# A change to a kernel

A Trainium2 kernel in raw Bass. Each change is traced through the code before it is run; then its result is given, and at the end why.

## The inputs

The reference program's inputs, by name, type and shape:

~~~text
dense_ctx: float32 [2048, 16]
ids: int32 [2048, 32]
tbl_0: float32 [125000, 32]
tbl_1: float32 [1000, 32]
tbl_2: float32 [1000, 32]
tbl_3: float32 [12500, 32]
tbl_4: float32 [1000, 32]
tbl_5: float32 [1000, 32]
tbl_6: float32 [1250, 32]
tbl_7: float32 [1250, 32]
tbl_8: float32 [1250, 32]
tbl_9: float32 [125000, 32]
tbl_10: float32 [12500, 32]
tbl_11: float32 [125000, 32]
tbl_12: float32 [12500, 32]
tbl_13: float32 [12500, 32]
tbl_14: float32 [1250, 32]
tbl_15: float32 [1250, 32]
tbl_16: float32 [1000, 32]
tbl_17: float32 [125000, 32]
tbl_18: float32 [125000, 32]
tbl_19: float32 [12500, 32]
tbl_20: float32 [1250, 32]
tbl_21: float32 [1250, 32]
tbl_22: float32 [1000, 32]
tbl_23: float32 [1250, 32]
tbl_24: float32 [125000, 32]
tbl_25: float32 [125000, 32]
tbl_26: float32 [12500, 32]
tbl_27: float32 [1250, 32]
tbl_28: float32 [1000, 32]
tbl_29: float32 [1250, 32]
tbl_30: float32 [1000, 32]
tbl_31: float32 [1000, 32]
W_top1: float32 [145, 512]
b_top1: float32 [512]
W_top2: float32 [512, 256]
b_top2: float32 [256]
W_top3: float32 [256, 1]
L0_rec_W0: float32 [128, 1024]
L0_rec_b0: float32 [128]
L0_rec_W1: float32 [128, 2048]
L0_rec_b1: float32 [128]
L0_rec_W2: float32 [1, 2048]
L0_rec_b2: float32 [1]
~~~

## The kernel

This version passes the check below. Parts that the changes do not touch are left out, as marked.

~~~python
import concourse.bass as bass
from concourse import mybir
from contextlib import ExitStack
def build(nc, dense_ctx, ids, tables, W_top1, b_top1, W_top2, b_top2, W_top3,
          W0, b0, W1, b1, W2, b2, out):
    f32 = mybir.dt.float32
    f32r = mybir.dt.float32r
    i32 = mybir.dt.int32
    ALU = mybir.AluOpType
    ACT = mybir.ActivationFunctionType
    AX = mybir.AxisListType
    BATCH, F = ids.shape
    D = tables[0].shape[1]
    ND = dense_ctx.shape[1]
    O = W0.shape[0]
    H = O // 2
    P = 128
    NBLK = BATCH // P
    DS = 8
    SPB = D // DS
    NSUP = NBLK * SPB
    W = DS * P
    HW = W // 2
    QW = W // 4
    OFF = (0, 0, F // 2, F // 2)
    FAR = (3, 7, 11, 15)
    NX, NH = 4, 4
    TURN = 4
# ... lines 29 to 31 left out
    L0 = [0, None, 1, 2, 3]
    N0, N1 = len(L0), len(L1)
    STEP = N1 + N0
    PLAIN, CUT = 0, 1
    CUTS = (1, 3, 6, 9, 12, 15)
    FOLD = N1 + L0.index(None)
    KIND = [CUT if p in CUTS or p == FOLD else PLAIN for p in range(STEP)]
    RING = [4, 4]
    NRAW = 2
    assert all(SPB * KIND.count(k) % RING[k] == 0 for k in (PLAIN, CUT))
    assert SPB * KIND.count(CUT) % NRAW == 0
    GRP = 2
    PE_IN, DVE_IN, HI_IN = 4, 6, 6
    AFTER = {PE_IN: [0], PE_IN + 1: [1]}
    def runs(n, f):
        start = 0
        for p in range(1, n + 1):
            if p == n or any(b != a + 1 for a, b in zip(f(p - 1), f(p))):
                yield start, p - start
                start = p
    def x_row(i, p):
        b, r = divmod(p, 32)
        return (r + OFF[b] + (FAR[b] if i is None else i)) % F
    def PIECES(t):
        k = TURN * t
        return [(0, k, P - 16), (P - 16, P - 16 + k, 16 - k), (P - k, 0, k)]
    NPIECES = 3 * (NH - 1)
    NARR = 1 + 3 + sum(1 for i in L0 if i is not None for b in range(4) for _ in
                       runs(32, lambda r: (x_row(i, 32 * b + r), x_row(None, 32 * b + r)))) \
        + sum(1 for i, t in L1 for _ in runs(P, lambda p: (x_row(i, p), (p + TURN * t) % H)))
    ctx = ExitStack()
    with ctx:
        def sb(name, shape, dt=f32):
            return ctx.enter_context(nc.sbuf_tensor(name, shape, dt))
        def ps(name, shape):
            return ctx.enter_context(nc.psum_tensor(name, shape, f32))
        def sem(name):
            return ctx.enter_context(nc.semaphore(name))
# ... lines 70 to 74 left out
        dense_work = sb("dense_work", [P, 32])
        xs = sb("xs", [P, 2, NX, W])
        y_arr = sb("y_arr", [P, W])
        xm = sb("xm", [P, W])
        xq = sb("xq", [P, 4, QW])
        hs = sb("hs", [P, 2, NH, W])
        plain = sb("plain", [P, RING[PLAIN], W])
        raw = sb("raw", [P, NRAW, W])
        high = sb("high", [P, RING[CUT], W], f32r)
        low = sb("low", [P, RING[CUT], W], f32r)
# ... lines 85 to 89 left out
        acc2 = sb("acc2", [P, QW])
        zs = sb("zs", [P, BATCH])
        zsx = sb("zsx", [64, BATCH])
        NPL, NCU = KIND.count(PLAIN), KIND.count(CUT)
        w_plain = sb("w_plain", [P, NPL, O])
        w_high = sb("w_high", [P, NCU, O], f32r)
        w_low = sb("w_low", [P, NCU, O], f32r)
        w2q = sb("w2q", [P, 2, P])
        wt1a = sb("wt1a", [P, T1])
        wt1b = sb("wt1b", [64, T1])
        wt2 = sb("wt2", [P, M1, T2])
# ... lines 101 to 104 left out
        bt1 = sb("bt1", [P, M1])
        bt2 = sb("bt2", [P, M2])
        ident = sb("ident", [P, P])
        sel4 = sb("sel4", [P, 4])
        stage = hs[:, :, :, :].rearrange("p a b c -> p (a b c)")
        w0s = stage[:, 0:F * F]
        w1s = stage[:, F * F:F * F + H * F]
        w1p = stage[:, F * F + H * F:F * F + 2 * H * F]
        w0p = stage[:, F * F + 2 * H * F:F * F + 2 * H * F + N0 * P]
        h1 = stage[:, 0:M1 * HW].rearrange("p (m c) -> p m c", m=M1)
        h2 = stage[:, M1 * HW:(M1 + M2) * HW].rearrange("p (m c) -> p m c", m=M2)
        y_xm = [(y_arr[:, :], xm[:, :]), (hs[:, 1, NH - 2, :], hs[:, 1, NH - 1, :])]
        y = stage[0:1, (M1 + M2) * HW:(M1 + M2) * HW + BATCH]
        Z0 = ps("Z0", [P, W])
        Z1 = ps("Z1", [P, W])
        TP = ps("TP", [P, 2 * HW])
        G = ps("G", [P, HW])
        S = ps("S", [P, HW])
# ... lines 123 to 126 left out
        const_ready = sem("const_ready")
        ident_ready = sem("ident_ready")
        cleared = sem("cleared")
        pool_step = sem("pool_step")
        gathered = sem("gathered")
        pool_held = sem("pool_held")
        sp_held = sem("sp_held")
        e_ready = sem("e_ready")
        w_arranged = sem("w_arranged")
        w_turned = sem("w_turned")
        w_cut = sem("w_cut")
        w_ready = sem("w_ready")
# ... lines 139 to 144 left out
        low_done = sem("low_done")
# ... lines 146 to 148 left out
        y_in = [sem("y_in0"), sem("y_in1")]
# ... lines 150 to 168 left out
        y_out = sem("y_out")
        def count(kind, n, s, last, p):
            return n * (SPB * KIND.count(kind)) + fixed(kind, s, last, p)
        def fixed(kind, s, last, p):
            l0 = KIND[N1:].count(kind)
            return 2 * l0 + s * KIND.count(kind) + KIND[:p].count(kind) \
                - (l0 if last and s == SPB - 1 else 0)
        def window(s, last, into):
            yield from ((s, p) for p in range(into, STEP if more(s, last) else N1))
            if not (last and s == SPB - 1):
                yield from ((s + 1, p) for p in range(into))
        def more(s, last):
            return not (last and s + 2 >= SPB)
        def arrangement(sup):
            src = e_gather[:, :].rearrange("p (f d) -> p d f", d=D)[:, sup * DS:(sup + 1) * DS, :]
            dst = e_work[:, sup * DS:(sup + 1) * DS, :].rearrange("p d (h b r) -> p d h b r", h=2, b=2)
            for half, first, to, n in ((0, 0, 0, F), (1, F // 2, 0, F // 2), (1, 0, F // 2, F // 2)):
                yield (dst[:, :, half, :, to:to + n],
                       src[:, :, first:first + n].unsqueeze(2).to_broadcast([P, DS, 2, n]))
        block = ctx.enter_context(nc.Block())
        @block.sync
        def _(sp):
            sp.dma_start(ids_all[:, :].rearrange("p (n f) -> p n f", f=F),
                         ids.rearrange("(n p) f -> p n f", p=P)).then_inc(ids_in, 16)
            sp.dma_start(dense_all[:, :].rearrange("p (n f) -> p n f", f=ND),
                         dense_ctx.rearrange("(n p) f -> p n f", p=P)).then_inc(dense_in, 16)
            sp.dma_start(w0s, W0).then_inc(w_in, 16)
            sp.dma_start(w1s[0:H, :], W1[H:O, :]).then_inc(w_in, 16)
            sp.dma_start(w1s[H:O, :], W1[0:H, :]).then_inc(w_in, 16)
# ... lines 198 to 222 left out
            def wait(semaphore, value):
                sp.wait_ge(semaphore, value)
                sp.sem_inc(sp_held, 1)
            def spread_y(slot, m, used, y_dst, xm_dst):
                x0 = xs[:, slot, 0, :]
                wait(t_evac, m * GRP + GRP)
                used()
                for b in range(4):
                    src = 64 * (b // 2) + FAR[b]
                    sp.dma_start(y_dst[32 * b:32 * b + 32, :], x0[src:src + 32, :]).then_inc(y_in[slot], 16)
                for half in range(2):
                    sp.dma_start(xm_dst[64 * half:64 * half + 64, :],
                                 x0[64 - 64 * half:128 - 64 * half, :]).then_inc(y_in[slot], 16)
            def spread_x(slot, m, used):
                wait(t_evac, m * GRP + GRP)
                for i in range(1, NX):
                    used(i)
                    for b in range(4):
                        src = 64 * (b // 2) + i
                        sp.dma_start(xs[32 * b:32 * b + 32, slot, i, :],
                                     xs[src:src + 32, slot, 0, :]).then_inc(x_in[slot][i], 16)
            def spread_h(slot, m):
                wait(h_ready, m * 2 + 2)
                for t in range(1, NH):
                    for dst, src, n in PIECES(t):
                        sp.dma_start(hs[dst:dst + n, slot, t, :], hs[src:src + n, slot, 0, :])\
                            .then_inc(h_in[slot], 16)
            spread_y(0, 0, lambda: None, *y_xm[0])
            spread_x(0, 0, lambda i: None)
# ... lines 252 to 255 left out
            def one_block(n, last):
                for s in range(SPB):
                    if not more(s, last):
                        continue
                    def products(p):
                        wait(plain_done, count(PLAIN, n, s, last, p))
                        wait(raw_done, count(CUT, n, s, last, p))
                    spread_y(s % 2, n * SPB + (s + 2), lambda: products(0), *y_xm[0])
                    spread_x(s % 2, n * SPB + (s + 2), lambda i: products(NH * (i + 1)))
                    spread_h(s % 2, n * SPB + (s + 2))
# ... lines 266 to 271 left out
        NSMALL = (12 + 6) * 16
        READY = 3 * SPB + 1
        @block.gpsimd
        def _(pool):
            pool.sem_inc(r_free, 1)
            def held():
                pool.sem_inc(pool_held, 1)
            def gather(m, fields):
                held()
                for f in fields:
                    nc.gpsimd.indirect_dma_start(
                        e_gather[:, f * D:(f + 1) * D], None, tables[f],
                        bass.IndirectOffsetOnAxis(ids_cur[:, f:f + 1], 0)).then_inc(gathered, 16)
                pool.wait_ge(gathered, m * (16 * F) + 16 * (fields[-1] + 1))
# ... lines 286 to 297 left out
            def arrange(m):
                for sup in range(SPB):
                    for dst, src in arrangement(sup):
                        nc.gpsimd.tensor_copy(dst, src).then_inc(e_ready, 1)
                nc.gpsimd.tensor_copy(dense_work[:, 0:ND], dense_all[:, bass.ds(m * ND, ND)])\
                    .then_inc(e_ready, 1)
                pool.wait_ge(e_ready, m * READY + READY)
            def fetch_ids(m, at):
                nc.gpsimd.tensor_copy(ids_cur[:, :], ids_all[:, bass.ds(m * F, F)])\
                    .then_inc(pool_step, 1)
                at += 1
                pool.wait_ge(pool_step, at)
                return at
# ... lines 311 to 313 left out
            BEGUN = at
            lo, hi = slice(0, H), slice(H, O)
            def add_direct(rows, count, slot, m, s):
                dst, src = zs[rows, bass.ds(m * P, P)], dsum[rows, slot, :]
                held()
                if s == 0:
                    nc.gpsimd.tensor_copy(dst, src).then_inc(count, 1)
                else:
                    nc.gpsimd.tensor_tensor(dst, dst, src, ALU.add).then_inc(count, 1)
                pool.wait_ge(count, m * SPB + (s + 1))
            def add_both(n, s, last):
                pool.wait_ge(summed, n * SPB + (s + 3))
                add_direct(lo, zs_low, s % 2, n, s)
                if more(s, last):
                    add_direct(hi, zs_high, s % 2, n + (s + 2) // SPB, (s + 2) % SPB)
            def add_layer2(n, s):
# ... lines 330 to 338 left out
                if s == SPB - 1:
                    held()
                    nc.gpsimd.tensor_tensor(zsx[rows, bass.ds(n * P, P)], acc2[rows, 0:P],
                                            acc2[rows, P:2 * P], ALU.add).then_inc(zs_ready, 1)
                    pool.wait_ge(zs_ready, n + 1)
            BLOCK = 1
            SPREAD = {1: range(0, 8), 2: range(8, 20), 3: range(20, F)}
            def one_block(n, at, copy, fetch, last):
                for s in range(SPB):
                    if s == 1 and copy:
                        pool.wait_ge(t_done, n * (SPB * GRP) + SPB * GRP)
                        held()
                        arrange(n + 1)
                    if s == 1 and fetch:
                        at = fetch_ids(n + 2, at)
                    if fetch and s in SPREAD:
                        gather(n + 2, SPREAD[s])
                    add_both(n, s, last)
                    add_layer2(n, s)
                return at
# ... lines 359 to 364 left out
            one_block(NBLK - 1, at, False, False, True)
        @block.scalar
        def _(act):
            def evac_t(slot, q, gi, n_dense):
                act.wait_ge(t_done, gi + (q + 1))
                if q == 0 and n_dense is not None:
                    nc.scalar.activation(zsx[0:ND, bass.ds(n_dense * P, P)],
                                         S[32:32 + ND, QW:QW + P], ACT.Copy).then_inc(dense_ready, 1)
                for c in range(2):
                    rows = slice(32 * (2 * q + c), 32 * (2 * q + c) + 32)
                    nc.scalar.activation(xq[rows, slot, :],
                                         TP[rows, q * HW + c * QW:q * HW + (c + 1) * QW], ACT.Copy)
                half = slice(q * HW, (q + 1) * HW)
                nc.scalar.activation(xs[:, slot % 2, 0, half], TP[:, half], ACT.Copy)\
                    .then_inc(t_evac, 1)
            def evac_z0(slot, g, tiles, sums):
                act.wait_ge(used[KIND[-1]], tiles + RING[KIND[-1]])
                for part in range(2):
                    nc.scalar.activation(hs[part * H:(part + 1) * H, slot, 0, :], Z0[0:H, :], ACT.Relu,
                                         bias=b0c[0:H, :]).then_inc(h_ready, 1)
                if sums is not None:
                    act.wait_ge(summed, sums)
                nc.scalar.activation(direct[H:O, :], Z0[H:O, :], ACT.Relu,
                                     bias=b0c[H:O, :]).then_inc(d0_ready, 1)
            def high_part(n_before, fix):
                act.wait_ge(raw_done, n_before + (fix + 1))
                act.wait_ge(used[CUT], n_before + (fix + 1))
                nc.scalar.activation(high[:, fix % RING[CUT], :], raw[:, fix % NRAW, :], ACT.Copy)\
                    .then_inc(high_done, 1)
            def high_parts(n, last, tiles):
                for s, p in tiles:
                    if KIND[p] == CUT:
                        high_part(n * (SPB * KIND.count(CUT)), fixed(CUT, s, last, p))
            act.sem_inc(z1h_ready, 1)
            act.wait_ge(dense_in, 16)
            act.wait_ge(const_ready, 3)
            nc.scalar.activation(dense_work[:, 0:ND], dense_all[:, 0:ND], ACT.Copy).then_inc(e_ready, 1)
            act.wait_ge(small_in, NSMALL)
            act.wait_ge(cleared, 6)
            l0 = [KIND[N1:].count(k) for k in (PLAIN, CUT)]
            for g in range(2):
                for q in range(GRP):
                    evac_t(g, q, g * GRP, 0 if g == 0 else None)
            for g in range(2):
                for c in range(l0[CUT]):
                    high_part(0, g * l0[CUT] + c)
                evac_z0(g, g, (g + 1) * l0[KIND[-1]], 1 if g else None)
            high_parts(0, False, [(0, p) for p in range(HI_IN)])
            def one_block(n, last):
                for s in range(SPB):
                    g = n * SPB + s
                    tiles = list(window(s, last, HI_IN))
                    lead = HI_IN - PE_IN
                    for p in range(PE_IN, N1):
                        if tiles and (more(s, last) or p + lead < N1):
                            high_parts(n, last, [tiles.pop(0)])
                        for q in AFTER.get(p, []) if more(s, last) else []:
                            if q == 0:
                                for kind, done in ((PLAIN, plain_done), (CUT, raw_done)):
                                    act.wait_ge(done, count(kind, n, s, last, NH))
                            evac_t((s + 2) % 4, q, n * (SPB * GRP) + (s + 2) * GRP,
                                   n + 1 if s + 2 == SPB else None)
                    act.wait_ge(used[KIND[N1 - 1]],
                                count(KIND[N1 - 1], n, s, last, N1) + RING[KIND[N1 - 1]])
                    act.wait_ge(summed, n * SPB + (s + 2))
                    nc.scalar.activation(direct[0:H, :], Z1[0:H, :], ACT.Relu,
                                         bias=b1c[0:H, :]).then_inc(d1_ready, 1)
                    for half in range(2):
                        last_half = nc.scalar.activation(
                            z1h[half * H:(half + 1) * H, :], Z1[H:O, half * HW:(half + 1) * HW],
                            ACT.Relu, bias=b1c[H:O, :])
                    last_half.then_inc(z1h_ready, 1)
                    high_parts(n, last, tiles[:-lead] if more(s, last) else [])
                    if more(s, last):
                        evac_z0(s % 2, n * SPB + (s + 2), count(KIND[-1], n, s, last, STEP),
                                n * SPB + (s + 2))
                        tiles = tiles[-lead:]
                    high_parts(n, last, tiles)
                    act.wait_ge(s_done, g + 1)
                    act.wait_ge(r_free, g + 1)
                    nc.scalar.activation(r2[32:36, :], S[0:4, 0:QW], ACT.Relu,
                                         bias=b2c[:, :]).then_inc(r_ready, 1)
# ... lines 447 to 449 left out
            with act.Fori(0, BATCH // HW) as c:
# ... lines 451 to 459 left out
                act.wait_ge(top3_done, c + 1)
                nc.scalar.activation(y[:, bass.ds(c * HW, HW)], G[0:1, :], ACT.Copy).then_inc(y_ready, 1)
        @block.vector
        def _(dve):
            nc.vector.memset(zsx[:, :], 0.0).then_inc(cleared, 1)
            nc.vector.memset(sel4[:, :], 0.0).then_inc(cleared, 1)
            dve.wait_ge(cleared, 2)
            for q in range(4):
                nc.vector.memset(sel4[32 * q:32 * q + 32, q:q + 1], 1.0).then_inc(cleared, 1)
            dve.wait_ge(w_in, 3 * 16)
            narranged = 0
            nc.vector.memset(w0p, 0.0).then_inc(w_arranged, 1)
            dve.wait_ge(w_arranged, 1)
            narranged += 1
            def diagonal(w, a, b, n):
                at = a * F + b
                return w[:, at:at + (F + 1) * (n - 1) + 1:F + 1]
            for t, i in enumerate(L0):
                if i is None:
                    pieces = [(32 * b, F // 2, 0, F // 2) for b in range(3)]
                else:
                    pieces = [(p, n, x_row(i, p), x_row(None, p)) for b in range(4) for p, n in
                              ((32 * b + p, n) for p, n in
                               runs(32, lambda r: (x_row(i, 32 * b + r), x_row(None, 32 * b + r))))]
                for p, n, a, b in pieces:
                    dst = w0p[:, t * P + p:t * P + p + n]
                    if a == b:
                        nc.vector.tensor_copy(dst, diagonal(w0s, a, b, n)).then_inc(w_arranged, 1)
                    else:
                        nc.vector.tensor_tensor(dst, diagonal(w0s, a, b, n), diagonal(w0s, b, a, n),
                                                ALU.add).then_inc(w_arranged, 1)
            for tile, (i, t) in enumerate(L1):
                for p, n in runs(P, lambda p: (x_row(i, p), (p + TURN * t) % H)):
                    nc.vector.tensor_copy(w1p[:, tile * P + p:tile * P + p + n],
                                          diagonal(w1s, (p + TURN * t) % H, x_row(i, p), n))\
                        .then_inc(w_arranged, 1)
            dve.wait_ge(w_turned, 2)
            turned = [(Z1, TP)[p // 8][:, p % 8 * O:(p % 8 + 1) * O] for p in range(N1)] \
                + [Z0[:, t * O:(t + 1) * O] for t in range(N0)]
            at = [0, 0]
            parts = []
            for kind, src in zip(KIND, turned):
                if kind == PLAIN:
                    nc.vector.tensor_copy(w_plain[:, at[PLAIN], :], src).then_inc(w_ready, 1)
                else:
                    nc.vector.tensor_copy(w_high[:, at[CUT], :], src).then_inc(w_cut, 1)
                    parts.append(src)
                at[kind] += 1
            dve.wait_ge(w_cut, NCU)
            for k, src in enumerate(parts):
                nc.vector.tensor_tensor(w_low[:, k, :], src, w_high[:, k, :].bitcast(f32),
                                        ALU.subtract).then_inc(w_ready, 1)
            dve.wait_ge(w_ready, NPL + NCU)
            fold = KIND[:FOLD].count(CUT)
            nc.vector.tensor_copy(w_high[32:64, fold, :], w_low[32:64, fold, :].bitcast(f32))\
                .then_inc(w_ready, 1)
            dve.wait_ge(gathered, 16 * F)
            dve.wait_ge(e_ready, 1)
            for sup in range(SPB):
                for dst, src in arrangement(sup):
                    nc.vector.tensor_copy(dst, src).then_inc(e_ready, 1)
            waiting = []
            def low_part():
                for n_before, fix, fold in waiting:
                    dve.wait_ge(high_done, n_before + (fix + 1))
                    rows = slice(64, P) if fold else slice(0, P)
                    part = high[rows, fix % RING[CUT], :]
                    dst = part if fold else low[:, fix % RING[CUT], :]
                    nc.vector.tensor_tensor(dst, raw[rows, fix % NRAW, :], part.bitcast(f32),
                                            ALU.subtract).then_inc(low_done, 1)
                waiting.clear()
            def product(kind, n_before, fix, in0, in1, fold=False):
                if kind == PLAIN:
                    dve.wait_ge(used[PLAIN], n_before + (fix + 1))
                    nc.vector.tensor_tensor(plain[:, fix % RING[PLAIN], :], in0, in1, ALU.mult)\
                        .then_inc(plain_done, 1)
                    low_part()
                else:
                    nc.vector.tensor_tensor(raw[:, fix % NRAW, :], in0, in1, ALU.mult)\
                        .then_inc(raw_done, 1)
                    low_part()
                    waiting.append((n_before, fix, fold))
            def layer0(slot, t, n_before, fix, nth, y, xm):
                i = L0[t]
                if t == 0:
                    dve.wait_ge(y_in[slot], nth * (16 * 6) + 16 * 6)
                elif i is not None:
                    dve.wait_ge(x_in[slot][i], nth * (16 * 4) + 16 * 4)
                product(KIND[N1 + t], n_before, fix, xs[:, slot, i or 0, :],
                        xm if i is None else y, i is None)
            def sum_direct(rows, slot):
                nc.vector.tensor_reduce(dsum[rows, slot, :],
                                        direct[rows, :].rearrange("p (d b) -> p b d", b=P),
                                        AX.X, ALU.add).then_inc(summed, 1)
            def tiles_of(n, last, tiles):
                for s, p in tiles:
                    n_before, fix = n * (SPB * KIND.count(KIND[p])), fixed(KIND[p], s, last, p)
                    if p >= N1:
                        layer0(s % 2, p - N1, n_before, fix,
                               n * (SPB // 2) + (s + 2) // 2, *y_xm[0])
                        continue
                    if p == 0:
                        per = 16 * NPIECES
                        dve.wait_ge(h_in[s % 2], n * (per * SPB // 2) + per * (s // 2 + 1))
                    i, t = L1[p]
                    product(KIND[p], n_before, fix, xs[:, s % 2, i, :], hs[:, s % 2, t, :])
            for g in range(2):
                for t in range(N0):
                    kind = KIND[N1 + t]
                    layer0(g, t, 0, g * KIND[N1:].count(kind) + KIND[N1:N1 + t].count(kind), 0, *y_xm[g])
            dve.wait_ge(d0_ready, 1)
            sum_direct(slice(H, O), 0)
            tiles_of(0, False, [(0, p) for p in range(DVE_IN)])
            low_part()
            dve.wait_ge(d0_ready, 2)
            sum_direct(slice(H, O), 1)
            def one_block(n, last):
                for s in range(SPB):
                    tiles_of(n, last, window(s, last, DVE_IN))
                    low_part()
                    dve.wait_ge(g_done, n * SPB + (s + 1))
                    nc.vector.tensor_tensor(v2[:, :], G[:, 0:QW], xq[:, s, :], ALU.mult)\
                        .then_inc(v_done, 1)
                    dve.wait_ge(d1_ready, n * SPB + (s + 1))
                    if more(s, last):
                        dve.wait_ge(d0_ready, n * SPB + (s + 3))
                        dve.wait_ge(zs_high, n * SPB + (s + 1))
                        sum_direct(slice(0, O), s % 2)
                    else:
                        dve.wait_ge(zs_low, n * SPB + (s - 1))
                        sum_direct(slice(0, H), s % 2)
            with dve.Fori(0, NBLK - 1) as n:
# ... lines 592 to 594 left out
        def _(pe):
            for kind in (PLAIN, CUT):
                pe.sem_inc(used[kind], RING[kind])
            pe.wait_ge(ident_ready, 1)
            pe.wait_ge(w_arranged, NARR)
            for t in range(N0):
                last = nc.tensor.transpose(Z0[:, t * O:(t + 1) * O], w0p[:, t * P:(t + 1) * P],
                                           ident[:, :])
            last.then_inc(w_turned, 1)
# ... lines 604 to 608 left out
            def turn(s, q):
                if s == 0 and q == 0:
                    nc.tensor.matmul(S[32:64, QW:QW + P], dense_work[:, :], ident[:, :],
                                     start=True, stop=True)
                for e in range(4):
                    last = nc.tensor.transpose(TP[:, q * HW + e * P:q * HW + (e + 1) * P],
                                               e_work[:, DS * s + 4 * q + e, :], ident[:, :])
                last.then_inc(t_done, 1)
            def tile(n_before, fix, p):
                Z, first, end = (Z1, 0, N1) if p < N1 else (Z0, N1, STEP)
                kind = KIND[p]
                w = KIND[:p].count(kind)
                slot = fix % RING[kind]
                if kind == PLAIN:
                    passes = [(w_plain, plain, plain_done)]
                elif p == FOLD:
                    passes = [(w_high, high, low_done)]
                else:
                    passes = [(w_high, high, high_done), (w_low, high, None), (w_high, low, low_done)]
                for k, (wt, features, done) in enumerate(passes):
                    if done is not None:
                        pe.wait_ge(done, n_before + (fix + 1))
                    for b in range(2):
                        cols = slice(b * HW, (b + 1) * HW)
                        last = nc.tensor.matmul(Z[:, cols], wt[:, w, :], features[:, slot, cols],
                                                start=(p == first and k == 0),
                                                stop=(p == end - 1 and k == len(passes) - 1))
                last.then_inc(used[kind], 1)
            pe.wait_ge(w_ready, NPL + NCU + 1)
            for g in range(2):
                pe.wait_ge(e_ready, 1 + 3 * (g + 1))
                for q in range(GRP):
                    if g:
                        pe.wait_ge(t_evac, q + 1)
                    turn(g, q)
            pe.wait_ge(small_in, NSMALL)
            pe.wait_ge(cleared, 6)
            for g in range(2):
                if g:
                    pe.wait_ge(d0_ready, g)
                for t in range(N0):
                    kind = KIND[N1 + t]
                    tile(0, g * KIND[N1:].count(kind) + KIND[N1:N1 + t].count(kind), N1 + t)
            def layer2_products(n, s):
                pe.wait_ge(z1h_ready, n * SPB + (s + 2))
                for c in range(2):
                    last = nc.tensor.matmul(G[:, 0:QW], w2q[:, c, :], z1h[:, c * QW:(c + 1) * QW],
                                            start=(c == 0), stop=(c == 1))
                last.then_inc(g_done, 1)
            def tile_of(n, s, last, p):
                if p == 0:
                    pe.wait_ge(z1h_ready, n * SPB + (s + 1))
                if p == N1:
                    pe.wait_ge(d0_ready, n * SPB + (s + 2))
                tile(n * (SPB * KIND.count(KIND[p])), fixed(KIND[p], s, last, p), p)
            for p in range(PE_IN):
                tile_of(0, 0, False, p)
            def one_block(n, last):
                for s in range(SPB):
                    after = (s, N1 + 1) if more(s, last) else (s + 1, 1)
                    for here, p in window(s, last, PE_IN):
                        tile_of(n, here, last, p)
                        for q in AFTER.get(p, []) if here == s and more(s, last) else []:
                            if q == 0 and s + 2 == SPB:
                                pe.wait_ge(e_ready, n * READY + 2 * READY)
                            pe.wait_ge(t_evac, n * (SPB * GRP) + (s + 1) * GRP + (q + 1))
                            turn((s + 2) % SPB, q)
                        if (here, p) == after:
                            layer2_products(n, s)
                    if last and s == SPB - 1:
                        layer2_products(n, s)
                    pe.wait_ge(v_done, n * SPB + (s + 1))
                    nc.tensor.matmul(S[0:4, 0:QW], sel4[:, :], v2[:, :], start=True, stop=True)\
                        .then_inc(s_done, 1)
            with pe.Fori(0, NBLK - 1) as n:
                one_block(n, False)
            one_block(NBLK - 1, True)
            pe.wait_ge(z1h_ready, NSUP + 1)
            with pe.Fori(0, BATCH // HW) as c:
                per = HW // P
                pe.wait_ge(zs_ready, c * per + per)
                pe.wait_ge(zs_low, c * (per * SPB) + per * SPB)
                pe.wait_ge(zs_high, c * (per * SPB) + per * SPB)
                pe.wait_ge(dense_ready, c * per + per)
                for m in range(M1):
                    dst = (Z0, Z1)[m // 2][:, m % 2 * HW:(m % 2 + 1) * HW]
                    nc.tensor.matmul(dst, wt1a[:, m * P:(m + 1) * P], zs[:, bass.ds(c * HW, HW)],
                                     start=True, stop=False)
                    nc.tensor.matmul(dst, wt1b[:, m * P:(m + 1) * P], zsx[:, bass.ds(c * HW, HW)],
                                     start=False, stop=True).then_inc(top1_done, 1)
                for k in range(M1):
                    pe.wait_ge(h1_ready, c * M1 + (k + 1))
# ... lines 701 to 710 left out
_INS = (["dense_ctx", "ids"] + [f"tbl_{f}" for f in range(32)]
        + ["W_top1", "b_top1", "W_top2", "b_top2", "W_top3"]
        + [f"L0_rec_{w}" for w in ("W0", "b0", "W1", "b1", "W2", "b2")])
def kernel(**inputs):
# ... lines 715 to 720 left out
    for name in _INS:
        a = _np.ascontiguousarray(inputs[name])
        arrays[f"in_{name}"] = a
        aps[name] = nc.dram_tensor(f"in_{name}", a.shape, _mybir.dt.from_np(a.dtype), kind="ExternalInput").ap()
    batch = inputs["ids"].shape[0]
    out = nc.dram_tensor("out_y", (batch, 1), _mybir.dt.float32, kind="ExternalOutput").ap()
# ... lines 727 to 731 left out
~~~

## The check

Each version is built for the chip and then run in the instruction-level simulator with its race detector on. The run must end, and the outputs must be finite and agree with the reference within bounds. A version can fail by a data race, a semaphore race, a deadlock, NaN or inf, wrong values, a read of memory that it has not written, or a refusal by the build. The simulator fills memory that was never written with NaN and refuses most reads of bytes that still belong to an earlier tile.

## Change 1, to the kernel above

~~~diff
--- before.py
+++ after.py
@@ -33,7 +33,7 @@
     N0, N1 = len(L0), len(L1)
     STEP = N1 + N0
     PLAIN, CUT = 0, 1
-    CUTS = (1, 3, 6, 9, 12, 15)
+    CUTS = (1, 3, 6, 9, 11, 13, 15)
     FOLD = N1 + L0.index(None)
     KIND = [CUT if p in CUTS or p == FOLD else PLAIN for p in range(STEP)]
     RING = [4, 4]
@@ -41,6 +41,7 @@
     assert all(SPB * KIND.count(k) % RING[k] == 0 for k in (PLAIN, CUT))
     assert SPB * KIND.count(CUT) % NRAW == 0
     GRP = 2
+    LOW_AFTER = 2
     PE_IN, DVE_IN, HI_IN = 4, 6, 6
     AFTER = {PE_IN: [0], PE_IN + 1: [1]}
     def runs(n, f):
@@ -56,7 +57,7 @@
         k = TURN * t
         return [(0, k, P - 16), (P - 16, P - 16 + k, 16 - k), (P - k, 0, k)]
     NPIECES = 3 * (NH - 1)
-    NARR = 1 + 3 + sum(1 for i in L0 if i is not None for b in range(4) for _ in
+    NARR = 1 + 6 + sum(1 for i in L0 if i is not None for b in range(4) for _ in
                        runs(32, lambda r: (x_row(i, 32 * b + r), x_row(None, 32 * b + r)))) \
         + sum(1 for i, t in L1 for _ in runs(P, lambda p: (x_row(i, p), (p + TURN * t) % H)))
     ctx = ExitStack()
@@ -75,7 +76,8 @@
         dense_work = sb("dense_work", [P, 32])
         xs = sb("xs", [P, 2, NX, W])
         y_arr = sb("y_arr", [P, W])
-        xm = sb("xm", [P, W])
+        xh = sb("xh", [P, HW])
+        xm = sb("xm", [P, HW])
         xq = sb("xq", [P, 4, QW])
         hs = sb("hs", [P, 2, NH, W])
         plain = sb("plain", [P, RING[PLAIN], W])
@@ -90,10 +92,11 @@
         acc2 = sb("acc2", [P, QW])
         zs = sb("zs", [P, BATCH])
         zsx = sb("zsx", [64, BATCH])
-        NPL, NCU = KIND.count(PLAIN), KIND.count(CUT)
+        NPL, NCU = KIND.count(PLAIN), KIND.count(CUT) - 1
         w_plain = sb("w_plain", [P, NPL, O])
         w_high = sb("w_high", [P, NCU, O], f32r)
         w_low = sb("w_low", [P, NCU, O], f32r)
+        w_fold = sb("w_fold", [P, 2, O], f32r)
         w2q = sb("w2q", [P, 2, P])
         wt1a = sb("wt1a", [P, T1])
         wt1b = sb("wt1b", [64, T1])
@@ -105,15 +108,19 @@
         bt1 = sb("bt1", [P, M1])
         bt2 = sb("bt2", [P, M2])
         ident = sb("ident", [P, P])
+        low_rows = sb("low_rows", [P, 1])
         sel4 = sb("sel4", [P, 4])
         stage = hs[:, :, :, :].rearrange("p a b c -> p (a b c)")
         w0s = stage[:, 0:F * F]
         w1s = stage[:, F * F:F * F + H * F]
         w1p = stage[:, F * F + H * F:F * F + 2 * H * F]
-        w0p = stage[:, F * F + 2 * H * F:F * F + 2 * H * F + N0 * P]
+        w0p = stage[:, F * F + 2 * H * F:F * F + 2 * H * F + (N0 + 1) * P]
+        fold_at = F * F + 2 * H * F + (N0 + 1) * P
+        wf, wf_high, wf_low = (stage[:, fold_at + k * 16:fold_at + k * 16 + 16] for k in range(3))
         h1 = stage[:, 0:M1 * HW].rearrange("p (m c) -> p m c", m=M1)
         h2 = stage[:, M1 * HW:(M1 + M2) * HW].rearrange("p (m c) -> p m c", m=M2)
-        y_xm = [(y_arr[:, :], xm[:, :]), (hs[:, 1, NH - 2, :], hs[:, 1, NH - 1, :])]
+        y_xm = [(y_arr[:, :], xm[:, :]), (hs[:, 1, NH - 2, :], hs[:, 1, NH - 1, 0:HW])]
+        x_halves = [xh[:, :], hs[:, 1, NH - 1, HW:W]]
         y = stage[0:1, (M1 + M2) * HW:(M1 + M2) * HW + BATCH]
         Z0 = ps("Z0", [P, W])
         Z1 = ps("Z1", [P, W])
@@ -127,6 +134,8 @@
         const_ready = sem("const_ready")
         ident_ready = sem("ident_ready")
         cleared = sem("cleared")
+        masked = sem("masked")
+        wf_step = sem("wf_step")
         pool_step = sem("pool_step")
         gathered = sem("gathered")
         pool_held = sem("pool_held")
@@ -185,6 +194,8 @@
             for half, first, to, n in ((0, 0, 0, F), (1, F // 2, 0, F // 2), (1, 0, F // 2, F // 2)):
                 yield (dst[:, :, half, :, to:to + n],
                        src[:, :, first:first + n].unsqueeze(2).to_broadcast([P, DS, 2, n]))
+        def columns(p):
+            return slice(0, HW) if p == FOLD else slice(0, W)
         block = ctx.enter_context(nc.Block())
         @block.sync
         def _(sp):
@@ -232,7 +243,8 @@
                     sp.dma_start(y_dst[32 * b:32 * b + 32, :], x0[src:src + 32, :]).then_inc(y_in[slot], 16)
                 for half in range(2):
                     sp.dma_start(xm_dst[64 * half:64 * half + 64, :],
-                                 x0[64 - 64 * half:128 - 64 * half, :]).then_inc(y_in[slot], 16)
+                                 x0[64 - 64 * half:128 - 64 * half, half * HW:(half + 1) * HW])\
+                        .then_inc(y_in[slot], 16)
             def spread_x(slot, m, used):
                 wait(t_evac, m * GRP + GRP)
                 for i in range(1, NX):
@@ -365,7 +377,7 @@
             one_block(NBLK - 1, at, False, False, True)
         @block.scalar
         def _(act):
-            def evac_t(slot, q, gi, n_dense):
+            def evac_t(slot, q, gi, n_dense, xh_dst):
                 act.wait_ge(t_done, gi + (q + 1))
                 if q == 0 and n_dense is not None:
                     nc.scalar.activation(zsx[0:ND, bass.ds(n_dense * P, P)],
@@ -375,6 +387,8 @@
                     nc.scalar.activation(xq[rows, slot, :],
                                          TP[rows, q * HW + c * QW:q * HW + (c + 1) * QW], ACT.Copy)
                 half = slice(q * HW, (q + 1) * HW)
+                rows = slice(64 * q, 64 * q + 64)
+                nc.scalar.activation(xh_dst[rows, :], TP[rows, half], ACT.Copy)
                 nc.scalar.activation(xs[:, slot % 2, 0, half], TP[:, half], ACT.Copy)\
                     .then_inc(t_evac, 1)
             def evac_z0(slot, g, tiles, sums):
@@ -386,15 +400,15 @@
                     act.wait_ge(summed, sums)
                 nc.scalar.activation(direct[H:O, :], Z0[H:O, :], ACT.Relu,
                                      bias=b0c[H:O, :]).then_inc(d0_ready, 1)
-            def high_part(n_before, fix):
+            def high_part(n_before, fix, cols):
                 act.wait_ge(raw_done, n_before + (fix + 1))
                 act.wait_ge(used[CUT], n_before + (fix + 1))
-                nc.scalar.activation(high[:, fix % RING[CUT], :], raw[:, fix % NRAW, :], ACT.Copy)\
+                nc.scalar.activation(high[:, fix % RING[CUT], cols], raw[:, fix % NRAW, cols], ACT.Copy)\
                     .then_inc(high_done, 1)
             def high_parts(n, last, tiles):
                 for s, p in tiles:
                     if KIND[p] == CUT:
-                        high_part(n * (SPB * KIND.count(CUT)), fixed(CUT, s, last, p))
+                        high_part(n * (SPB * KIND.count(CUT)), fixed(CUT, s, last, p), columns(p))
             act.sem_inc(z1h_ready, 1)
             act.wait_ge(dense_in, 16)
             act.wait_ge(const_ready, 3)
@@ -404,10 +418,10 @@
             l0 = [KIND[N1:].count(k) for k in (PLAIN, CUT)]
             for g in range(2):
                 for q in range(GRP):
-                    evac_t(g, q, g * GRP, 0 if g == 0 else None)
+                    evac_t(g, q, g * GRP, 0 if g == 0 else None, x_halves[g])
             for g in range(2):
-                for c in range(l0[CUT]):
-                    high_part(0, g * l0[CUT] + c)
+                for c, p in enumerate(p for p in range(N1, STEP) if KIND[p] == CUT):
+                    high_part(0, g * l0[CUT] + c, columns(p))
                 evac_z0(g, g, (g + 1) * l0[KIND[-1]], 1 if g else None)
             high_parts(0, False, [(0, p) for p in range(HI_IN)])
             def one_block(n, last):
@@ -423,7 +437,7 @@
                                 for kind, done in ((PLAIN, plain_done), (CUT, raw_done)):
                                     act.wait_ge(done, count(kind, n, s, last, NH))
                             evac_t((s + 2) % 4, q, n * (SPB * GRP) + (s + 2) * GRP,
-                                   n + 1 if s + 2 == SPB else None)
+                                   n + 1 if s + 2 == SPB else None, x_halves[0])
                     act.wait_ge(used[KIND[N1 - 1]],
                                 count(KIND[N1 - 1], n, s, last, N1) + RING[KIND[N1 - 1]])
                     act.wait_ge(summed, n * SPB + (s + 2))
@@ -466,6 +480,10 @@
             dve.wait_ge(cleared, 2)
             for q in range(4):
                 nc.vector.memset(sel4[32 * q:32 * q + 32, q:q + 1], 1.0).then_inc(cleared, 1)
+            nc.vector.memset(low_rows[:, :], 0.0).then_inc(masked, 1)
+            dve.wait_ge(masked, 1)
+            for half in range(2):
+                nc.vector.memset(low_rows[64 * half + 32:64 * half + 64, :], 1.0).then_inc(masked, 1)
             dve.wait_ge(w_in, 3 * 16)
             narranged = 0
             nc.vector.memset(w0p, 0.0).then_inc(w_arranged, 1)
@@ -476,11 +494,22 @@
                 return w[:, at:at + (F + 1) * (n - 1) + 1:F + 1]
             for t, i in enumerate(L0):
                 if i is None:
-                    pieces = [(32 * b, F // 2, 0, F // 2) for b in range(3)]
-                else:
-                    pieces = [(p, n, x_row(i, p), x_row(None, p)) for b in range(4) for p, n in
-                              ((32 * b + p, n) for p, n in
-                               runs(32, lambda r: (x_row(i, 32 * b + r), x_row(None, 32 * b + r))))]
+                    nc.vector.tensor_tensor(wf, diagonal(w0s, 0, F // 2, 16), diagonal(w0s, F // 2, 0, 16),
+                                            ALU.add).then_inc(wf_step, 1)
+                    dve.wait_ge(wf_step, 1)
+                    nc.vector.tensor_copy(wf_high.bitcast(f32r), wf).then_inc(wf_step, 1)
+                    dve.wait_ge(wf_step, 2)
+                    nc.vector.tensor_tensor(wf_low, wf, wf_high, ALU.subtract).then_inc(wf_step, 1)
+                    dve.wait_ge(wf_step, 3)
+                    for half in range(2):
+                        for k, (part, sign) in enumerate(((wf_high, -1.0), (wf_low, -1.0), (wf_high, 1.0))):
+                            at = (t + half * (N0 - t)) * P + 64 * half + 16 * k
+                            nc.vector.tensor_scalar(w0p[:, at:at + 16], part, sign, None, ALU.mult)\
+                                .then_inc(w_arranged, 1)
+                    continue
+                pieces = [(p, n, x_row(i, p), x_row(None, p)) for b in range(4) for p, n in
+                          ((32 * b + p, n) for p, n in
+                           runs(32, lambda r: (x_row(i, 32 * b + r), x_row(None, 32 * b + r))))]
                 for p, n, a, b in pieces:
                     dst = w0p[:, t * P + p:t * P + p + n]
                     if a == b:
@@ -498,7 +527,9 @@
                 + [Z0[:, t * O:(t + 1) * O] for t in range(N0)]
             at = [0, 0]
             parts = []
-            for kind, src in zip(KIND, turned):
+            for p, (kind, src) in enumerate(zip(KIND, turned)):
+                if p == FOLD:
+                    continue
                 if kind == PLAIN:
                     nc.vector.tensor_copy(w_plain[:, at[PLAIN], :], src).then_inc(w_ready, 1)
                 else:
@@ -509,44 +540,52 @@
             for k, src in enumerate(parts):
                 nc.vector.tensor_tensor(w_low[:, k, :], src, w_high[:, k, :].bitcast(f32),
                                         ALU.subtract).then_inc(w_ready, 1)
-            dve.wait_ge(w_ready, NPL + NCU)
-            fold = KIND[:FOLD].count(CUT)
-            nc.vector.tensor_copy(w_high[32:64, fold, :], w_low[32:64, fold, :].bitcast(f32))\
-                .then_inc(w_ready, 1)
+            for half, t in enumerate((FOLD - N1, N0)):
+                nc.vector.tensor_copy(w_fold[:, half, :], Z0[:, t * O:(t + 1) * O]).then_inc(w_ready, 1)
             dve.wait_ge(gathered, 16 * F)
             dve.wait_ge(e_ready, 1)
             for sup in range(SPB):
                 for dst, src in arrangement(sup):
                     nc.vector.tensor_copy(dst, src).then_inc(e_ready, 1)
             waiting = []
-            def low_part():
-                for n_before, fix, fold in waiting:
+            def low_parts(after=0):
+                while waiting and waiting[0][3] >= after:
+                    n_before, fix, fold, _ = waiting.pop(0)
                     dve.wait_ge(high_done, n_before + (fix + 1))
-                    rows = slice(64, P) if fold else slice(0, P)
-                    part = high[rows, fix % RING[CUT], :]
-                    dst = part if fold else low[:, fix % RING[CUT], :]
-                    nc.vector.tensor_tensor(dst, raw[rows, fix % NRAW, :], part.bitcast(f32),
-                                            ALU.subtract).then_inc(low_done, 1)
-                waiting.clear()
+                    raw_part, high_part = raw[:, fix % NRAW, :], high[:, fix % RING[CUT], :].bitcast(f32)
+                    dst = low[:, fix % RING[CUT], :]
+                    if fold:
+                        nc.vector.scalar_tensor_tensor(
+                            dst[:, 0:HW], raw_part[:, 0:HW], low_rows[:, 0:1], high_part[:, 0:HW],
+                            ALU.mult, ALU.subtract).then_inc(low_done, 1)
+                    else:
+                        nc.vector.tensor_tensor(dst, raw_part, high_part, ALU.subtract)\
+                            .then_inc(low_done, 1)
             def product(kind, n_before, fix, in0, in1, fold=False):
                 if kind == PLAIN:
                     dve.wait_ge(used[PLAIN], n_before + (fix + 1))
                     nc.vector.tensor_tensor(plain[:, fix % RING[PLAIN], :], in0, in1, ALU.mult)\
                         .then_inc(plain_done, 1)
-                    low_part()
                 else:
-                    nc.vector.tensor_tensor(raw[:, fix % NRAW, :], in0, in1, ALU.mult)\
+                    if fix >= NRAW:
+                        dve.wait_ge(low_done, n_before + (fix - NRAW + 1))
+                    cols = slice(0, HW) if fold else slice(0, W)
+                    nc.vector.tensor_tensor(raw[:, fix % NRAW, cols], in0, in1, ALU.mult)\
                         .then_inc(raw_done, 1)
-                    low_part()
-                    waiting.append((n_before, fix, fold))
-            def layer0(slot, t, n_before, fix, nth, y, xm):
+                waiting[:] = [(*w[:3], w[3] + 1) for w in waiting]
+                low_parts(LOW_AFTER)
+                if kind == CUT:
+                    waiting.append((n_before, fix, fold, 0))
+            def layer0(slot, t, n_before, fix, nth, y, xm, xh):
                 i = L0[t]
                 if t == 0:
                     dve.wait_ge(y_in[slot], nth * (16 * 6) + 16 * 6)
                 elif i is not None:
                     dve.wait_ge(x_in[slot][i], nth * (16 * 4) + 16 * 4)
-                product(KIND[N1 + t], n_before, fix, xs[:, slot, i or 0, :],
-                        xm if i is None else y, i is None)
+                if i is None:
+                    product(KIND[N1 + t], n_before, fix, xh, xm, True)
+                else:
+                    product(KIND[N1 + t], n_before, fix, xs[:, slot, i, :], y)
             def sum_direct(rows, slot):
                 nc.vector.tensor_reduce(dsum[rows, slot, :],
                                         direct[rows, :].rearrange("p (d b) -> p b d", b=P),
@@ -556,7 +595,7 @@
                     n_before, fix = n * (SPB * KIND.count(KIND[p])), fixed(KIND[p], s, last, p)
                     if p >= N1:
                         layer0(s % 2, p - N1, n_before, fix,
-                               n * (SPB // 2) + (s + 2) // 2, *y_xm[0])
+                               n * (SPB // 2) + (s + 2) // 2, *y_xm[0], x_halves[0])
                         continue
                     if p == 0:
                         per = 16 * NPIECES
@@ -566,20 +605,23 @@
             for g in range(2):
                 for t in range(N0):
                     kind = KIND[N1 + t]
-                    layer0(g, t, 0, g * KIND[N1:].count(kind) + KIND[N1:N1 + t].count(kind), 0, *y_xm[g])
+                    layer0(g, t, 0, g * KIND[N1:].count(kind) + KIND[N1:N1 + t].count(kind), 0, *y_xm[g],
+                           x_halves[g])
             dve.wait_ge(d0_ready, 1)
             sum_direct(slice(H, O), 0)
             tiles_of(0, False, [(0, p) for p in range(DVE_IN)])
-            low_part()
+            low_parts()
             dve.wait_ge(d0_ready, 2)
             sum_direct(slice(H, O), 1)
             def one_block(n, last):
                 for s in range(SPB):
                     tiles_of(n, last, window(s, last, DVE_IN))
-                    low_part()
+                    if last and s == SPB - 1:
+                        low_parts()
                     dve.wait_ge(g_done, n * SPB + (s + 1))
                     nc.vector.tensor_tensor(v2[:, :], G[:, 0:QW], xq[:, s, :], ALU.mult)\
                         .then_inc(v_done, 1)
+                    low_parts()
                     dve.wait_ge(d1_ready, n * SPB + (s + 1))
                     if more(s, last):
                         dve.wait_ge(d0_ready, n * SPB + (s + 3))
@@ -597,7 +639,7 @@
                 pe.sem_inc(used[kind], RING[kind])
             pe.wait_ge(ident_ready, 1)
             pe.wait_ge(w_arranged, NARR)
-            for t in range(N0):
+            for t in range(N0 + 1):
                 last = nc.tensor.transpose(Z0[:, t * O:(t + 1) * O], w0p[:, t * P:(t + 1) * P],
                                            ident[:, :])
             last.then_inc(w_turned, 1)
@@ -617,24 +659,26 @@
             def tile(n_before, fix, p):
                 Z, first, end = (Z1, 0, N1) if p < N1 else (Z0, N1, STEP)
                 kind = KIND[p]
-                w = KIND[:p].count(kind)
                 slot = fix % RING[kind]
-                if kind == PLAIN:
+                if p == FOLD:
+                    passes = [(None, low, low_done)]
+                elif kind == PLAIN:
                     passes = [(w_plain, plain, plain_done)]
-                elif p == FOLD:
-                    passes = [(w_high, high, low_done)]
                 else:
                     passes = [(w_high, high, high_done), (w_low, high, None), (w_high, low, low_done)]
+                w = sum(1 for q in range(p) if KIND[q] == kind and q != FOLD)
                 for k, (wt, features, done) in enumerate(passes):
                     if done is not None:
                         pe.wait_ge(done, n_before + (fix + 1))
                     for b in range(2):
                         cols = slice(b * HW, (b + 1) * HW)
-                        last = nc.tensor.matmul(Z[:, cols], wt[:, w, :], features[:, slot, cols],
+                        weights = w_fold[:, b, :] if p == FOLD else wt[:, w, :]
+                        last = nc.tensor.matmul(Z[:, cols], weights,
+                                                features[:, slot, slice(0, HW) if p == FOLD else cols],
                                                 start=(p == first and k == 0),
                                                 stop=(p == end - 1 and k == len(passes) - 1))
                 last.then_inc(used[kind], 1)
-            pe.wait_ge(w_ready, NPL + NCU + 1)
+            pe.wait_ge(w_ready, NPL + NCU + 2)
             for g in range(2):
                 pe.wait_ge(e_ready, 1 + 3 * (g + 1))
                 for q in range(GRP):
@@ -665,7 +709,7 @@
                 tile_of(0, 0, False, p)
             def one_block(n, last):
                 for s in range(SPB):
-                    after = (s, N1 + 1) if more(s, last) else (s + 1, 1)
+                    after = (s, N1 + 2) if more(s, last) else (s + 1, 1)
                     for here, p in window(s, last, PE_IN):
                         tile_of(n, here, last, p)
                         for q in AFTER.get(p, []) if here == s and more(s, last) else []:
~~~

### Trace

1. Hunks in order.
 - CUTS gains 11 and 13 and drops 12. LOW_AFTER = 2. NARR goes from 1+3 to 1+6.
 - `xm` is halved. New `xh`, `w_fold`, `low_rows`, `masked`, `wf_step`. NCU excludes FOLD.
 - `w0p` has N0+1 blocks, with wf scratch behind it. `x_halves` is added. spread_y copies xm by column halves.
 - evac_t also writes xh. high_part takes columns. DVE builds the mask and the signed fold weights.
 - low_parts delays by age, product waits on `low_done`, and the flush moves after `v_done`.
 - PE does a sixth transpose and a single fold pass from `low`, waits NPL+NCU+2, and `after` moves to N1+2.

2. Sizes. `products(NH * (i + 1))` reaches 16 and w1s is H*F = 2048 wide, so N1 = 16, STEP = 21, FOLD = 17, SPB = 4, W = 1024, HW = 512. CUT positions are 1,3,6,9,11,13,15,17: 8 CUT and 13 PLAIN. 32 and 52 divide by 4, and 32 by 2, so the asserts hold.

3. Stage columns. w0s is 0:1024, w1s ends at 3072, w1p at 5120, w0p at 5120+768 = 5888, and scratch ends at 5936. The prologue xm starts at 7168, y at 6144, and `hs[:, 1, NH - 1, HW:W]` at 7680. No overlap. Six transposes fill 768 of Z0's 1024 columns, none crossing column 512.

4. Weight counts. The fold branch increments `w_arranged` 2*3 = 6 times, plus the memset, so NARR matches. `w_cut` gets 7 = NCU. `w_ready` gets 13+7+2, which equals PE's wait. The wf chain waits at `wf_step` 1, 2 and 3 between dependent operations, and `dve.wait_ge(w_arranged, 1)` puts the zero memset first.

5. Is the fold arithmetic right? Half 0 has rows 0-15 with -wh, 16-31 with -wl, 32-47 with +wh, and the rest zero. Features are `raw*mask - high`: rows 0-31 give -high, rows 32-63 give raw-high. The sum is high*wh + high*wl + low*wh. The rows must hold the same 16 pairs: x0 row r times its partner r+16 mod 32 gives pair k on row k and again on row 16+k, and block 32-63 repeats that. In rows 64-127 the fields start at 16, giving the same pairs. Block N0 has its weights at 64, 80 and 96, with the mask 1 from 96. All three parts agree.

6. Are the column halves paired? `xh[0:64]` takes TP columns 0:512 and `xh[64:128]` columns 512:1024. xm half 0 is x0[64:128, 0:512] and half 1 is x0[0:64, 512:1024]. PE sends w_fold[0] into bank 0 and w_fold[1] into bank 1, both reading low[:, slot, 0:512]. Consistent. The fold's raw and high are written and read only in 0:512, so no unwritten columns are read.

7. low_rows: its last two memsets have no direct `masked` wait. Later DVE instructions increment w_arranged; PE waits for NARR, then raises w_turned, for which DVE waits. The Trainium skill gives VectorE a strict FIFO queue, and the round trip puts the memsets long before the first fold. The zero memset is ordered by `masked` 1.

8. xh reuse. For group s+2, ACT writes xh after tile 4. Before it, q == 0 waits for plain_done and raw_done at count(..., NH), i.e. products 0-3 of s, which follow the previous FOLD product. The read side: y_in comes from SP after t_evac, incremented by the activation after the xh write, and t == 0 waits for y_in. xm is overwritten only after products(0). In the prologue group 1 has its own half, and spread_h overwrites it only after evac_z0(1), past its product.

9. raw reuse. Product fix waits for low_done of fix-2. Is that low already issued? CUT spacing is at least 2, also 15→17→next 1, and in the tail 15→next 1. So fix-2 lies at least 4 products back and its low went out after 2. Low also followed high_done, so ACT has read raw. Prologue fixes 0 and 1 skip the wait; fix 2 waits for low_done 1, issued after t = 3.

10. Can the delay deadlock with the PLAIN ring? With low k held until product k+2, those two products may need the PLAIN four back. For 16 that is 8, for 18 it is 10, for 19 it is 12, for next 2 it is 18, for next 5 it is 20: none requires PE to pass a tile whose low is still held. Low 17 goes out after 19, low 3 after 5.

11. The moved flush. DVE's window ends at next p = 5; CUT 3 has age 2 there and is issued before `g_done`. Nothing is pending. The last window ends at 15, with low 15 pending, and `if last and s == SPB - 1: low_parts()` issues it.

12. ACT order. With more, high 17 is issued at p = 15, then ACT waits for PE tile 15; low 15 comes after product 17, which needs low 13 and, through product 16, y_in and plain 8 consumed. Without more (last block, s = 2), low 15 follows products (3,0) and (3,1); these need plain 8 consumed and low 13 done, not ACT's later highs. Then Z1 is evacuated, high (3,1) follows, low (3,1) comes after product (3,3), and PE reaches `after` = (3,1). With more, layer2 after tile 18 needs low 17 from after product 19, whose ring entry is 12. No cycle.

13. Ring of high/low. ACT waits for used four back: high 17 needs tile 9, next 3 needs 13. A FOLD `used` follows low_done, so high was read. Correct order.

14. Operands. The stt reads SBUF tensors and a [P,1] scalar, all from partition 0; low and w_fold are written as f32r. Memsets start at 32 and 96. SBUF grows by 1024+4-512 bytes plus padding; allocations left out prevent a total. w index is 0-6 for CUT.

15. Weighed: the riskiest new access is the single xh buffer, closed by `act.wait_ge(done, count(kind, n, s, last, NH))`; next is the held low across g_done, closed by p = 3 ageing out at p = 5. No fault found; the forecast is that it passes, with unseen space and builder signatures as the residue.

Verdict before the run: it passes the check (chance of passing: 85 in 100).

### Result

The version passed the check.

## Why change 1 passed

A near version deadlocked:

~~~text
DeadlockException: Deadlock detected!
simulate(): machine quiescent with 23 timeline(s) still parked — deadlock:
  Core 0: DVE waits for PE, PE waits for DVE.
  The program has branches, so an instruction said to be still to come may never run.
  Core 0: DVE is stuck at I-2694 (TensorTensor, kernel.py:620): g_done (Sem144) is 63 and must be >= 64. PE I-3863 (Matmult, kernel.py:697) would add 1, but comes 3 instructions after I-3859, where PE is stuck.
  Core 0: PE is stuck at I-3859 (Matmult, kernel.py:674): low_done (Sem124) is 511 and must be >= 512. DVE I-2696 (TensorTensor, kernel.py:562) would add 1, but comes 1 instruction after I-2694, where DVE is stuck.
[cut]
~~~

From that version to this one:

~~~diff
--- before.py
+++ after.py
@@ -617,4 +617,6 @@
                 for s in range(SPB):
                     tiles_of(n, last, window(s, last, DVE_IN))
+                    if last and s == SPB - 1:
+                        low_parts()
                     dve.wait_ge(g_done, n * SPB + (s + 1))
                     nc.vector.tensor_tensor(v2[:, :], G[:, 0:QW], xq[:, s, :], ALU.mult)\
~~~

The weak place is the delay in `low_parts(LOW_AFTER)`. A CUT product's low part is issued only after two further products, so one can still be held when DVE reaches `dve.wait_ge(g_done, n * SPB + (s + 1))`. Ordinary windows run on to position 5 of the next group. CUT 3 reaches age 2 at product 5, so nothing is held. The last window has no next group: it ends at 15, itself CUT, so its low part is still waiting. PE needs that part for tile 15's third pass, and there layer 2 comes only afterwards, under `if last and s == SPB - 1: layer2_products(n, s)`.

The guard `if last and s == SPB - 1: low_parts()` issues the part before the wait. The near version lacks exactly these two lines. Its message shows the circle: `g_done` is 63 of 64, PE is stuck with `low_done` at 511 of 512, and the DVE subtraction I-2696 that would add 1 stands behind the stuck I-2694. The count fits: 64 groups of 8 CUT products make 512, so the missing one is the very last. The later `low_parts()` after `v_done` comes too late. The deciding rule comes from code and message: DVE issues in order, so a wait also blocks the work its signaller needs.

On a chip. No chip run of this version is shown, and a pass in the simulator leaves that open.

The trace in hindsight. The forecast was right. Step 11 decided it: it found CUT 3 already out at product 5 and low 15 pending in the last window, and named the guard. Recounted: 8 CUT and 13 PLAIN positions, ring predecessors 8, 10, 12, 18 and 20 in step 10, at least 4 products between a raw slot's uses in step 9, and 516 bytes of growth in step 14. Step 2 inferred N1 = 16 because `L1` is left out; the message's 512 over 64 groups agrees with 8 CUT positions. The pass settles the unseen space and the builder's acceptance of the new operands for this check. Step 15 ranked `xh` reuse as riskiest and the held low part second; the near version failed at the second.

To carry over. When a change defers work that another engine needs, list what is still deferred at every wait on that engine, above all in the last trip, where the window is shorter and no later item pushes the work out.
